# A change to a kernel

A Trainium2 kernel in Tile. Each change is traced through the code before it is run; then its result is given, and at the end why.

## The kernel

This version passes the check below.

~~~python
from contextlib import ExitStack
import concourse.bass as bass
import concourse.tile as tile
from concourse import mybir
from concourse.masks import make_identity
from concourse._compat import with_exitstack
F32 = mybir.dt.float32
BF16 = mybir.dt.bfloat16
AF = mybir.ActivationFunctionType
ALU = mybir.AluOpType
AX = mybir.AxisListType
P = 128
T = 512
NST = 16
NTAP = 4
RANK = 8
GROUP = 16
HEAD = 64
@with_exitstack
def kernel_body(
    ctx: ExitStack,
    tc: tile.TileContext,
    x: bass.AP,
    norm_g: bass.AP,
    norm_b: bass.AP,
    in_w: bass.AP,
    conv_w: bass.AP,
    conv_b: bass.AP,
    xp_w: bass.AP,
    dt_w: bass.AP,
    dt_b: bass.AP,
    a_log: bass.AP,
    d_par: bass.AP,
    op_w: bass.AP,
    proj_w: bass.AP,
    proj_b: bass.AP,
    skip: bass.AP,
    wqk: bass.AP,
    wv: bass.AP,
    b_qkv: bass.AP,
    w_out: bass.AP,
    b_out: bass.AP,
    out: bass.AP,
):
    nc = tc.nc
    B, C, L = x.shape
    NC = C // P
    NT = L // T
    DI = conv_b.shape[0]
    NH = DI // P
    SUB = T // P
    LANE = 32
    CUT = T - T // 4
    BLK = 32
    KS = P // BLK
    NQ = NST // KS
    NJ = P // BLK
    const = ctx.enter_context(tc.tile_pool(name="const", bufs=1))
    small = ctx.enter_context(tc.tile_pool(name="small", bufs=2))
    wk = ctx.enter_context(tc.tile_pool(name="wk", bufs=2))
    LEAD = 2
    dram = ctx.enter_context(tc.tile_pool(name="dram", bufs=2, space=bass.MemoryType.DRAM))
    ps_y = ctx.enter_context(tc.tile_pool(name="ps_y", bufs=1, space=bass.MemoryType.PSUM))
    ps_c = ctx.enter_context(tc.tile_pool(name="ps_c", bufs=1, space=bass.MemoryType.PSUM))
    ps_d = ctx.enter_context(tc.tile_pool(name="ps_d", bufs=LEAD, space=bass.MemoryType.PSUM))
    ps_w = ctx.enter_context(tc.tile_pool(name="ps_w", bufs=4, space=bass.MemoryType.PSUM))
    held, now, due = [0], [None], []
    def work_bank(name, behind=1):
        held[0] += behind
        return ps_w.tile([P, T], F32, tag="w", name=name)
    def free(n=1):
        held[0] -= n
    def later(n, what):
        done = []
        def both():
            what()
            done.append(True)
        if now[0] is None:
            both()
        else:
            due.append((now[0] + n, both))
        return done
    def until(*done):
        while not all(done):
            yield "wait"
    def pause(n):
        return until(later(n, lambda: None))
    def room(when="wait"):
        while now[0] is not None and held[0] >= limit[0]:
            yield when
    limit, norming = [0], []
    def cols(v, b):
        return v[b].rearrange("(c p) l -> p c l", p=P)
    def mm(out_, lhsT, rhs, abreast=1, **how):
        work["mm"] += (0.25 if rhs.dtype == BF16 else 1.0) * rhs.shape[-1] / T / abreast
        nc.tensor.matmul(out_, lhsT, rhs, **how)
    work = {"mm": 0.0}
    def no_tile(spare=0):
        return now[0] is not None and held_x[0] + spare >= TILES
    def new_tile(name):
        held_x[0] += 1
        return wk.tile([P, NC, T], F32, tag="x", name=name, bufs=TILES)
    def load_now(src, name):
        xt = new_tile(name)
        nc.sync.dma_start(xt, src)
        return xt
    def load(src, name):
        while no_tile():
            yield "wait"
        return load_now(src, name)
    TILES = 3
    held_x = [0]
    def free_x():
        held_x[0] -= 1
    def load_x(b, t, why):
        return load(cols(x, b)[:, :, t * T : (t + 1) * T], f"x{why}_{b}_{t}")
    ident = const.tile([P, P], F32, tag="ident", name="ident")
    make_identity(nc, ident)
    ones = const.tile([P, LANE], F32, tag="ones", name="ones")
    nc.vector.memset(ones, 1.0)
    mean = const.tile([P, 1], F32, tag="mean", name="mean")
    nc.vector.memset(mean, 0.0)
    for i in range(NC):
        nc.vector.memset(mean[i * LANE : i * LANE + 1, :], 1.0 / C)
    grp = const.tile([P, P // GROUP, GROUP], F32, tag="grp", name="grp")
    nc.gpsimd.memset(grp, 1.0 / GROUP)
    nc.gpsimd.affine_select(
        out=grp, in_=grp, compare_op=ALU.is_ge, fill=0.0, base=0,
        pattern=[[-GROUP, P // GROUP], [0, GROUP]], channel_multiplier=1,
    )
    nc.gpsimd.affine_select(
        out=grp, in_=grp, compare_op=ALU.is_ge, fill=0.0, base=GROUP - 1,
        pattern=[[GROUP, P // GROUP], [0, GROUP]], channel_multiplier=-1,
    )
    grp = grp.rearrange("p g i -> p (g i)")
    sel = const.tile([P, NQ, KS, BLK], BF16, tag="sel", name="sel")
    nc.vector.memset(sel, 0.0)
    for i in range(1, 4):
        r = slice(i * LANE, (i + 1) * LANE)
        nc.vector.tensor_copy(
            sel[r].rearrange("p q k i -> p (q k) i"),
            ident[r, i * LANE : i * LANE + NST].unsqueeze(2).to_broadcast([LANE, NST, BLK]),
        )
    sel = sel.rearrange("p q k i -> p q (k i)")
    minus = const.tile([P, P], BF16, tag="minus", name="minus")
    nc.vector.memset(minus, 0.0)
    nc.vector.tensor_scalar(minus[2 * LANE :, :], ident[2 * LANE :, :], -1.0, None, ALU.mult)
    fold = const.tile([P, BLK], F32, tag="fold", name="fold")
    for k in range(KS):
        r = slice(k * BLK, (k + 1) * BLK)
        nc.vector.tensor_copy(fold[r, :], ident[r, r])
    eps = const.tile([P, 1], F32, tag="eps", name="eps")
    nc.vector.memset(eps, 1e-5)
    mhalf = const.tile([P, NC], F32, tag="mhalf", name="mhalf")
    nc.vector.memset(mhalf, -0.5)
    def column(v, n, name):
        t = const.tile([P, n], F32, tag=name, name=name)
        nc.scalar.dma_start(t, v.rearrange("(c p) -> p c", p=P))
        return t
    def rows(v, t, queue=nc.scalar):
        queue.dma_start(t, v.rearrange("(c p) f -> p c f", p=P))
        return t
    def const_rows(v, name):
        return rows(v, const.tile([P, v.shape[0] // P, v.shape[1]], F32, tag=name, name=name))
    w_cv = const.tile([P, NTAP, DI], F32, tag="w_cv", name="w_cv")
    w_x = wk.tile([P, DI], F32, tag="bx", name="w_x", bufs=3)
    nc.scalar.dma_start(w_x, in_w[:, 0:DI])
    conv_bc = wk.tile([P, NTAP, DI], F32, tag="h", name="conv_bc", bufs=2)
    nc.scalar.dma_start(conv_bc, conv_w.partition_broadcast(P))
    nc.vector.tensor_tensor(w_cv, conv_bc, w_x.unsqueeze(1).to_broadcast([P, NTAP, DI]), ALU.mult)
    w_z = const.tile([P, DI], F32, tag="w_z", name="w_z")
    nc.scalar.dma_start(w_z, in_w[:, DI : 2 * DI])
    cb = column(conv_b, NH, "cb")
    w_xp = const.tile([P, NH, P], F32, tag="w_xp", name="w_xp")
    nc.vector.memset(w_xp, 0.0)
    for i in range(1, 4):
        nc.scalar.dma_start(
            w_xp[:, :, i * LANE : i * LANE + NST],
            xp_w[:, RANK + NST : RANK + 2 * NST].rearrange("(c p) f -> p c f", p=P),
        )
    nc.scalar.dma_start(
        w_xp[:, :, 0 : RANK + NST],
        xp_w[:, 0 : RANK + NST].rearrange("(c p) f -> p c f", p=P),
    )
    nc.scalar.dma_start(
        w_xp[:, :, LANE + NST : LANE + NST + RANK], xp_w[:, 0:RANK].rearrange("(c p) f -> p c f", p=P)
    )
    w_dt = const.tile([NH * LANE, P], F32, tag="w_dt", name="w_dt")
    nc.vector.memset(w_dt, 0.0)
    for e in range(NH):
        r = e * (LANE + NST)
        nc.scalar.dma_start(w_dt[r : r + RANK, :], dt_w[:, e * P : (e + 1) * P])
    dtb = column(dt_b, NH, "dtb")
    dpar = column(d_par, NH, "dpar")
    dg = const.tile([P, NH, P], F32, tag="dg", name="dg")
    for e in range(NH):
        nc.vector.tensor_scalar(dg[:, e, :], ident, dpar[:, e : e + 1], None, ALU.mult)
    g_sb = column(norm_g, NC, "g_sb")
    b_sb = column(norm_b, NC, "b_sb")
    skd = ident
    a_sb = rows(a_log, wk.tile([P, NH, NST], F32, tag="sq", name="a_sb", bufs=4))
    w_op = const_rows(op_w, "w_op")
    sk = const.tile([P, 1], F32, tag="sk", name="sk")
    nc.scalar.dma_start(sk, skip.partition_broadcast(P))
    w_pr = const_rows(proj_w, "w_pr")
    pb = column(proj_b, NC, "pb")
    w_qk = const_rows(wqk, "w_qk")
    bqk = const.tile([P, 2 * C], BF16, tag="bqk", name="bqk")
    b_all = wk.tile([P, 2 * C], F32, tag="bx", name="b_all", bufs=3)
    nc.scalar.dma_start(b_all, b_qkv[0 : 2 * C].partition_broadcast(P))
    bv = column(b_qkv[2 * C : 3 * C], NC, "bv")
    bo = column(b_out, NC, "bo")
    nc.vector.tensor_copy(bqk, b_all)
    for i in (2, 3):
        r = slice(i * LANE, P)
        nc.vector.tensor_tensor(b_all[r, :], b_all[r, :], bqk[r, :], ALU.subtract)
        nc.vector.tensor_copy(bqk[r, :], b_all[r, :])
    a_k = wk.tile([P, NH, KS, NQ], F32, tag="sq", name="a_k", bufs=4)
    nc.scalar.activation(a_k, a_sb.rearrange("p e (q k) -> p e k q", k=KS), AF.Exp)
    nc.vector.tensor_scalar(a_k, a_k, -1.0, None, ALU.mult)
    a_t = const.tile([P, NH, NJ, NQ], F32, tag="a_t", name="a_t")
    for k in range(KS):
        for j in range(NJ):
            nc.sync.dma_start(
                a_t[k * BLK : (k + 1) * BLK, :, j, :], a_k[j * BLK : (j + 1) * BLK, :, k, :]
            )
    nc.vector.tensor_scalar(skd, ident, sk, None, ALU.mult)
    for o in range(NC):
        pw = work_bank(f"pw_{o}")
        for c in range(NC):
            mm(
                pw[:, 0:1], w_pr[:, c, o * P : (o + 1) * P], b_sb[:, c : c + 1],
                start=(c == 0), stop=(c == NC - 1),
            )
        nc.vector.tensor_tensor(pb[:, o : o + 1], pb[:, o : o + 1], pw[:, 0:1], ALU.add)
    for c in range(NC):
        nc.vector.tensor_scalar(w_pr[:, c, :], w_pr[:, c, :], g_sb[:, c : c + 1], None, ALU.mult)
    def stats_tile(name):
        return small.tile([P, NC, NT, 6], F32, tag="stats", name=name)
    def stats_end(stats, name):
        mv = small.tile([P, NC, 2], F32, tag="mv", name=f"mv_{name}")
        for c in range(NC):
            nc.vector.bn_aggr(mv[:, c, :], stats[:, c, :, :].rearrange("p t s -> p (t s)"))
        cm = small.tile([P, NC], F32, tag="cm", name=f"cm_{name}")
        nc.vector.tensor_copy(cm, mv[:, :, 0])
        pm = work_bank(f"pm_{name}")
        mm(pm[:, 0:NC], grp, cm, start=True, stop=True)
        gm = small.tile([P, NC], F32, tag="gm", name=f"gm_{name}")
        nc.vector.tensor_copy(gm, pm[:, 0:NC])
        dev = small.tile([P, NC], F32, tag="dev", name=f"dev_{name}")
        nc.vector.tensor_tensor(dev, cm, gm, ALU.subtract)
        nc.vector.tensor_tensor(dev, dev, dev, ALU.mult)
        nc.vector.tensor_tensor(dev, dev, mv[:, :, 1], ALU.add)
        pv = work_bank(f"pv_{name}")
        mm(pv[:, 0:NC], grp, dev, start=True, stop=True)
        gr = small.tile([P, NC], F32, tag="gr", name=f"gr_{name}", bufs=4)
        nc.vector.tensor_scalar(gr, pv[:, 0:NC], 1e-5, None, ALU.add)
        free(2)
        nc.gpsimd.tensor_tensor(gr, gr, mhalf, ALU.pow)
        off = small.tile([P, NC], F32, tag="off", name=f"off_{name}", bufs=4)
        ngm = small.tile([P, NC], F32, tag="ngm", name=f"ngm_{name}", bufs=4)
        nc.vector.tensor_scalar(ngm, gm, -1.0, None, ALU.mult)
        nc.vector.tensor_tensor(off, ngm, gr, ALU.mult)
        return gr, off, ngm
    def group_norm(dst, xt, norm):
        gr, off, _ = norm
        for c in range(NC):
            nc.scalar.activation(
                dst[:, c, :], xt[:, c, :], AF.Identity,
                bias=off[:, c : c + 1], scale=gr[:, c : c + 1],
            )
            if c == 1:
                yield "free"
        yield
    def bc(v, n):
        return v.unsqueeze(1).to_broadcast([P, n, v.shape[-1]])
    def layer_norm(v, name, gained):
        def means(parts, what, when):
            yield from room()
            sums = work_bank(f"{what}_sums_{name}")
            for c in range(NC):
                mm(
                    sums[c * LANE : (c + 1) * LANE, :], ones, parts[c],
                    start=True, stop=True, abreast=NC,
                )
            got = wk.tile([P, T], F32, tag="sq", name=f"{what}_got_{name}", bufs=4)
            def take():
                nc.scalar.copy(got, sums)
                free()
            copied = later(2, take)
            yield
            yield from until(copied)
            yield when
            yield from room(when)
            bank = work_bank(f"{what}_{name}")
            mm(bank, mean.to_broadcast([P, P]), got, start=True, stop=True)
            return bank
        while norming:
            yield "wait"
        norming.append(name)
        mu = yield from means([v[:, c, :] for c in range(NC)], "mu", "one ahead")
        yield "wide"
        nc.vector.tensor_tensor(v, v, bc(mu, NC), ALU.subtract)
        free()
        yield "free"
        sqs = []
        for c in range(NC):
            sqs.append(wk.tile([P, T], F32, tag="sq", name=f"sq_{name}_{c}", bufs=4))
            nc.scalar.activation(sqs[c], v[:, c, :], AF.Square)
            if c == 1:
                yield "free"
        var = yield from means(sqs, "var", "two ahead")
        rs = wk.tile([P, T], F32, tag="sq", name=f"rs_{name}", bufs=4)
        def root():
            nc.scalar.activation(rs, var, AF.Ln, bias=eps)
            nc.scalar.activation(var, rs, AF.Exp, scale=-0.5)
        rooted = later(2, root)
        yield
        yield from until(rooted)
        yield "wide"
        nc.vector.tensor_tensor(v, v, bc(var, NC), ALU.mult)
        free()
        norming.clear()
        yield
        if gained:
            for c in range(NC):
                nc.scalar.activation(
                    v[:, c, :], v[:, c, :], AF.Identity,
                    bias=b_sb[:, c : c + 1], scale=g_sb[:, c : c + 1],
                )
                if c % 2:
                    yield "free"
    def normed(xn, pad, prev_pad, b, t, norm):
        body = xn[:, :, NTAP - 1 : NTAP - 1 + T]
        nc.sync.dma_start(body, cols(x, b)[:, :, t * T : (t + 1) * T])
        yield "free"
        if prev_pad is None:
            nc.gpsimd.memset(xn[:, :, 0 : NTAP - 1], 0.0)
        else:
            nc.gpsimd.tensor_copy(xn[:, :, 0 : NTAP - 1], prev_pad)
        yield from group_norm(body, body, norm)
        yield from layer_norm(body, f"a_{b}_{t}", True)
        nc.gpsimd.tensor_copy(pad, xn[:, :, T : T + NTAP - 1])
    def projected(ym, stats, x1, b, t):
        nm = f"{b}_{t}"
        yield from layer_norm(ym, f"b_{nm}", False)
        while no_tile():
            yield "wait"
        xt = new_tile(f"xr_{nm}")
        taken = []
        def take(o, pp):
            nc.scalar.activation(xt[:, o, :], pp, AF.Identity, bias=pb[:, o : o + 1])
            free()
        for o in range(NC):
            yield from room()
            pp = work_bank(f"pp_{nm}_{o}")
            for c in range(NC):
                mm(
                    pp, w_pr[:, c, o * P : (o + 1) * P], ym[:, c, :],
                    start=(c == 0), stop=(c == NC - 1),
                )
                if c == 1:
                    yield "more"
            taken.append(later(2, lambda o=o, pp=pp: take(o, pp)))
            yield
        yield from until(*taken)
        nc.gpsimd.dma_start(xt, cols(x, b)[:, :, t * T : (t + 1) * T], accum_op=ALU.add)
        yield from pause(4)
        for o in range(NC):
            nc.vector.bn_stats(stats[:, o, t, :], xt[:, o, :])
            if o % 2:
                yield
        nc.sync.dma_start(x1, xt)
        later(2, free_x)
    def inputs(f, xn, c, nm):
        xz = f["xz"] = wk.tile([P, 2, NH, T], F32, tag="xz", name=f"xz_{nm}", bufs=3)
        pc = [None] * NH
        def taps(e, ks):
            for k in ks:
                mm(
                    pc[e], w_cv[:, k, e * P : (e + 1) * P], xn[:, c, k : k + T],
                    start=(k == 0), stop=(k == NTAP - 1),
                )
        def take(e):
            nc.scalar.activation(xz[:, 0, e, :], pc[e], AF.Identity, bias=cb[:, e : e + 1])
        for e in range(NH):
            pc[e] = work_bank(f"pc_{nm}_{e}", 0)
            taps(e, range(NTAP // 2))
            yield
            taps(e, range(NTAP // 2, NTAP))
            later(2, lambda e=e: take(e))
            yield
        for e in range(NH):
            pz = work_bank(f"pz_{nm}_{e}", 0)
            mm(
                pz, w_z[:, e * P : (e + 1) * P], xn[:, c, NTAP - 1 : NTAP - 1 + T],
                start=True, stop=True,
            )
            later(2, lambda e=e, pz=pz: nc.scalar.copy(xz[:, 1, e, :], pz))
            yield
    def time_banks(f, nm):
        f["pt"] = [work_bank(f"pt_{nm}_{e}", 0) for e in range(NH)]
        for e in range(NH):
            r = slice(e * LANE, (e + 1) * LANE)
            mm(f["pt"][e], w_dt[r, :], f["dtr"][r, :], start=True, stop=True, abreast=NH)
    def time_steps(f, nm):
        for e in range(NH):
            nc.scalar.activation(
                f["both"][:, 0, e, :], f["pt"][e], AF.Softplus, bias=dtb[:, e : e + 1]
            )
    def to_rows(f, v, nm):
        if v:
            nc.gpsimd.tensor_tensor(f["both"][:, 1], f["both"][:, 0], f["xz"][:, 0], ALU.mult)
        d_rows = dram.tile([P, NH, T], F32, tag=f"d_rows{v}", name=f"d_rows{v}_{nm}")
        nc.sync.dma_start(d_rows, f["both"][:, v])
        f["d_rows", v] = d_rows
    def spread(f, e, nm):
        d = wk.tile([P, 2, NJ, T], F32, tag="d_all", name=f"d_all_{nm}_{e}")
        for v in range(2):
            src = f["d_rows", v].rearrange("(j i) e t -> i e j t", i=BLK)[:, e]
            for k in range(KS):
                nc.sync.dma_start(d[k * BLK : (k + 1) * BLK, v], src)
        f["d_all", e] = d
    def mixers(f, nm):
        pd = work_bank(f"pd_{nm}", 0)
        for e in range(NH):
            mm(pd, w_xp[:, e, :], f["xz"][:, 0, e, :], start=(e == 0), stop=(e == NH - 1))
        yield
        f["both"] = wk.tile([P, 2, NH, T], F32, tag="dt", name=f"dt_{nm}", bufs=1)
        dtr = f["dtr"] = f["both"][0 : 2 * LANE, 1, NH - 1, :]
        nc.scalar.copy(dtr, pd[0 : 2 * LANE, :])
        b_rows = f["b_rows"] = dram.tile([NST, T], F32, tag="b_rows", name=f"b_rows_{nm}", bufs=3)
        nc.sync.dma_start(b_rows, dtr[RANK : RANK + NST, :])
        c_rows = f["c_rows"] = dram.tile(
            [NST, T - CUT], F32, tag="c_rows", name=f"c_rows_{nm}", bufs=3
        )
        nc.sync.dma_start(c_rows, dtr[LANE : LANE + NST, CUT:])
        parts = f["parts"] = wk.tile([P, CUT], BF16, tag="parts", name=f"parts_{nm}", bufs=3)
        nc.scalar.copy(parts, pd[:, :CUT])
        for i in (2, 3):
            yield
            mm(pd[:, :CUT], minus, parts, start=False, stop=True, skip_group_check=True)
            yield
            nc.scalar.copy(parts[i * LANE :, :], pd[i * LANE :, :CUT])
    JJ = NJ // 2
    SLOTS = NH * NQ * JJ
    AWAY = (2, 10)
    BEHIND = [s + 1 for s in AWAY]
    def place(g):
        n, r = divmod(g, SLOTS)
        e, r = divmod(r, NQ * JJ)
        return n, e, *divmod(r, JJ)
    b_all, c_all, c_sb, dAs, bxs, hs, ys = {}, {}, {}, {}, {}, {}, {}
    def for_states(dst, rows_, q):
        for k in range(KS):
            nc.sync.dma_start(
                dst[k * BLK : (k + 1) * BLK, :], rows_[q * KS + k, :].partition_broadcast(BLK)
            )
    def b_row(g):
        n, e, q, _ = place(g)
        b_all[g // JJ] = wk.tile([P, T], F32, tag="b_all", name=f"b_all_{g}", bufs=3)
        for_states(b_all[g // JJ], fs[n]["b_rows"], q)
    def c_tail(g):
        n, e, q, _ = place(g)
        c_sb[g // JJ] = wk.tile([P, T - CUT], F32, tag="c_sb", name=f"c_sb_{g}", bufs=2)
        for_states(c_sb[g // JJ], fs[n]["c_rows"], q)
    def c_row(g):
        n, e, q, _ = place(g)
        got = ps_c.tile([P, CUT], F32, tag="c", name=f"c_all_{g}")
        mm(got, sel[:, q, :], fs[n]["parts"], start=True, stop=True)
        c_all[g // JJ] = got
    def decay(k):
        n, e, q, jj = place(k // 2)
        j = jj * 2 + k % 2
        dAs[k] = ps_d.tile([P, T], F32, tag="dA", name=f"dA_{k}")
        nc.scalar.activation(
            dAs[k], fs[n]["d_all", e][:, 0, j, :], AF.Exp, scale=a_t[:, e, j, q : q + 1]
        )
    def drive(g):
        n, e, q, jj = place(g)
        bxs[g] = wk.tile([P, 2, T], F32, tag="bx", name=f"bx_{g}", bufs=3)
        nc.gpsimd.tensor_tensor(
            bxs[g], fs[n]["d_all", e][:, 1, jj * 2 : jj * 2 + 2, :], bc(b_all[g // JJ], 2), ALU.mult
        )
    def slot(g, last, after):
        n, e, q, jj = place(g)
        b, t, c = steps[n]
        if g + 2 < last:
            drive(g + 2)
        if jj == 0:
            if g + 3 * JJ < last:
                b_row(g + 3 * JJ)
            hs[g // JJ] = wk.tile([P, NJ, T], F32, tag="h", name=f"h_{g}", bufs=2)
        elif g + 1 < last:
            c_tail(g + 1)
        h = hs[g // JJ]
        for i in range(2):
            j = jj * 2 + i
            nc.vector.tensor_tensor_scan(
                h[:, j, :], dAs.pop(2 * g + i), bxs[g][:, i, :],
                0.0 if t == 0 else st[:, c, e, q, j : j + 1], ALU.mult, ALU.add,
            )
            if 2 * g + i + LEAD < 2 * last:
                decay(2 * g + i + LEAD)
            if i == 0 and g and (g - 1) % SLOTS not in BEHIND:
                product(g - 1, last)
        del bxs[g]
        if jj == JJ - 1:
            nc.gpsimd.tensor_copy(st[:, c, e, q, :], h[:, :, T - 1])
            nc.gpsimd.tensor_tensor(
                h[:, :, CUT:], h[:, :, CUT:], bc(c_sb.pop(g // JJ), NJ), ALU.mult
            )
        if g % SLOTS in BEHIND:
            product(g, last)
        after()
    def product(g, last):
        _, _, _, jj = place(g)
        own = hs[g // JJ][:, jj * 2 : jj * 2 + 2, :CUT]
        nc.vector.tensor_tensor(own, own, bc(c_all[g // JJ], 2), ALU.mult)
        if jj == JJ - 1:
            if g + 1 < last:
                c_row(g + 1)
            fold_states(g)
    def fold_states(g):
        n, e, q, _ = place(g)
        if q == 0:
            ys[n, e] = ps_y.tile([P, T], F32, tag="y", name=f"y_{n}_{e}")
            mm(ys[n, e], dg[:, e, :], fs[n]["xz"][:, 0, e, :], start=True, stop=False)
        h = hs.pop(g // JJ)
        for j in range(NJ):
            mm(
                ys[n, e][j * BLK : (j + 1) * BLK, :], fold, h[:, j, :],
                start=False, stop=(q == NQ - 1), abreast=NJ,
            )
    def take_y(f, n, e):
        nc.scalar.copy(f["xz"][:, 0, e, :], ys.pop((n, e)))
    def gate(f, e):
        nc.gpsimd.tensor_tensor(
            f["xz"][:, 1, e, :], f["xz"][:, 1, e, :], f["xz"][:, 0, e, :], ALU.mult
        )
    def out_proj(f, xn, c, nm):
        po = f["po"] = work_bank(f"po_{nm}", 0)
        mm(po, skd, xn[:, c, NTAP - 1 : NTAP - 1 + T], start=True, stop=False)
        for e in range(NH):
            mm(po, w_op[:, e, :], f["xz"][:, 1, e, :], start=False, stop=(e == NH - 1))
    def with_skip(f, xn, c):
        nc.scalar.copy(xn[:, c, NTAP - 1 : NTAP - 1 + T], f["po"])
    def stats0(stats, b):
        for t in range(NT):
            xt = yield from load_x(b, t, "s")
            yield
            for c in range(NC):
                nc.vector.bn_stats(stats[:, c, t, :], xt[:, c, :])
                if c == NC - 1:
                    later(1, free_x)
                if c % 2:
                    yield "wait" if c == NC - 1 else None
    def attention(b, x1s, stats):
        both = wk.tile([P, NC, C], F32, tag="m3", name=f"kq_{b}", bufs=1)
        kq = both[:, 0, 0 : C // 2].rearrange("p (c d) -> p c d", c=NC)
        tiles = {}
        def fetch(t, why, spare=1):
            if t < NT and t not in tiles and not no_tile(spare):
                x1 = load_now(x1s[t], f"x{why}_{b}_{t}")
                tiles[t] = x1, pause(2)
        def fetched(t, why):
            fetch(t, why)
            while t not in tiles:
                yield "wait"
                fetch(t, why, 0)
            x1, landing = tiles.pop(t)
            yield from landing
            return x1
        qk, ready = {}, {}
        def relu(i, pq):
            nc.scalar.activation(qk[i], pq, AF.Relu)
            free()
        def add(pk, first):
            if first:
                nc.vector.tensor_copy(kq, pk)
            else:
                nc.vector.tensor_tensor(kq, pk, kq, ALU.add)
            free()
        def sums(v):
            yield from until(ready.pop(2 * v), ready.pop(2 * v + 1))
            yield from room()
            q, k = qk.pop(2 * v), qk.pop(2 * v + 1)
            pk = work_bank(f"pk_{b}_{v}")[:, 0 : C // 2].rearrange("p (c d) -> p c d", c=NC)
            for p in range(NC):
                for i in range(P // HEAD):
                    r = slice(p * P + i * HEAD, p * P + (i + 1) * HEAD)
                    mm(
                        pk[i * HEAD : (i + 1) * HEAD, p, :], q[:, r], k[:, r],
                        start=(p == 0), stop=(p == NC - 1), skip_group_check=True,
                    )
            return later(2, lambda: add(pk, v == 0))
        fetch(0, "a")
        yield
        norm = stats_end(stats, f"b{b}")
        yield
        for v in range(NT * SUB):
            t, u = divmod(v, SUB)
            if u == 0:
                gn = yield from fetched(t, "a")
                yield "free"
                yield from group_norm(gn, gn, norm)
            for j in range(2):
                yield from room()
                i = 2 * v + j
                pq = work_bank(f"pq_{b}_{i}")
                mm(
                    pq, sel[:, 0, 0:1].to_broadcast([P, P]), bqk[:, j * C : (j + 1) * C],
                    start=True, stop=False,
                )
                for c in range(NC):
                    mm(
                        pq, gn[:, c, u * P : (u + 1) * P], w_qk[:, c, j * C : (j + 1) * C],
                        start=False, stop=(c == NC - 1),
                    )
                    if c == 1:
                        yield "more"
                qk[i] = both[:, 1 + i % 3, :]
                ready[i] = later(2, lambda i=i, pq=pq: relu(i, pq))
                if u:
                    fetch(t + 1, "a")
                if (u, j) == (SUB - 1, 1):
                    later(1, free_x)
                yield
                if v and j == 0:
                    yield from sums(v - 1)
                    yield
        added = yield from sums(NT * SUB - 1)
        yield
        yield from until(added)
        m2 = yield from load(w_out.rearrange("(c p) f -> p c f", p=P), f"w_o_{b}")
        w_v = yield from load(wv.rearrange("(c p) f -> p c f", p=P), f"w_v_{b}")
        kqn = wk.tile([P, NC, P], F32, tag="res", name=f"kqn_{b}", bufs=1)
        nc.gpsimd.memset(kqn, 0.0)
        nrm = small.tile([P, NC], F32, tag="nrm", name=f"nrm_{b}")
        nc.vector.tensor_reduce(nrm, kq, AX.X, ALU.add)
        nc.vector.tensor_scalar(nrm, nrm, 1e-6, None, ALU.add)
        nc.vector.reciprocal(nrm, nrm)
        for i in range(P // HEAD):
            r = slice(i * HEAD, (i + 1) * HEAD)
            nc.vector.tensor_tensor(
                kqn[r, :, r], kq[r, :, :],
                nrm[r, :].unsqueeze(2).to_broadcast([HEAD, NC, HEAD]), ALU.mult,
            )
        yield
        taken = []
        def take2(p, pm):
            nc.scalar.copy(m2[:, p, :], pm)
            free()
        for p in range(NC):
            yield from room()
            pm = work_bank(f"pm2_{b}_{p}")
            mm(pm, kqn[:, p, :], m2[:, p, :], start=True, stop=True)
            taken.append(later(2, lambda p=p, pm=pm: take2(p, pm)))
            yield
        yield from until(*taken)
        gr, _, ngm = norm
        m3 = wk.tile([P, NC, C], F32, tag="m3", name=f"m3_{b}", bufs=1)
        taken = []
        def take3(m, pm):
            nc.scalar.activation(m3[:, m, :], pm, AF.Copy, scale=gr[:, m : m + 1])
            free()
        for m in range(NC):
            yield from room()
            pm = work_bank(f"pm3_{b}_{m}")
            for p in range(NC):
                mm(
                    pm, w_v[:, p, m * P : (m + 1) * P], m2[:, p, :],
                    start=(p == 0), stop=(p == NC - 1),
                )
                if p == 1:
                    yield "more"
            taken.append(later(2, lambda m=m, pm=pm: take3(m, pm)))
            yield
        yield from until(*taken)
        fetch(0, "b")
        ob = small.tile([P, NC], F32, tag="ob", name=f"ob_{b}")
        taken = []
        def offset(o, pm):
            nc.vector.tensor_tensor(ob[:, o : o + 1], pm[:, 0:1], bo[:, o : o + 1], ALU.add)
            free()
        for o in range(NC):
            yield from room()
            pm = work_bank(f"pob_{b}_{o}")
            for p in range(NC):
                mm(
                    pm[:, 0:1], m2[:, p, o * P : (o + 1) * P], bv[:, p : p + 1],
                    start=(p == 0), stop=False,
                )
            for m in range(NC):
                mm(
                    pm[:, 0:1], m3[:, m, o * P : (o + 1) * P], ngm[:, m : m + 1],
                    start=False, stop=(m == NC - 1),
                )
            taken.append(later(2, lambda o=o, pm=pm: offset(o, pm)))
            yield
        yield from until(*taken)
        free_x()
        free_x()
        for o in range(NC):
            for k in range(P // BLK):
                r = slice(k * BLK, (k + 1) * BLK)
                v = m3[r, o, o * P + k * BLK : o * P + (k + 1) * BLK]
                nc.vector.tensor_tensor(v, v, fold[r, :], ALU.add)
        def store(t, o, pp):
            res = wk.tile([P, T], F32, tag="res", name=f"res_{b}_{t}_{o}", bufs=1)
            nc.scalar.activation(res, pp, AF.Identity, bias=ob[:, o : o + 1])
            nc.sync.dma_start(cols(out, b)[:, o, t * T : (t + 1) * T], res)
            free()
        for t in range(NT):
            x1 = yield from fetched(t, "b")
            for o in range(NC):
                yield from room()
                pp = work_bank(f"pr_{b}_{t}_{o}")
                for m in range(NC):
                    mm(
                        pp, m3[:, m, o * P : (o + 1) * P], x1[:, m, :],
                        start=(m == 0), stop=(m == NC - 1),
                    )
                    if m == 1:
                        yield "more"
                later(2, lambda t=t, o=o, pp=pp: store(t, o, pp))
                fetch(t + 1, "b")
                if o == NC - 1:
                    later(1, free_x)
                yield
    steps = [(b, t, c) for b in range(B) for t in range(NT) for c in range(NC)]
    N = len(steps)
    names = [f"{b}_{t}_{c}" for b, t, c in steps]
    fs = [{} for _ in steps]
    xn, pads = {}, {}
    norms, stats1, x1s = {}, {}, {}
    st = const.tile([P, NC, NH, NQ, NJ], F32, tag="st", name="st")
    def run(pieces):
        for _ in pieces:
            pass
    def input_norm(b):
        stats = stats_tile(f"st0_{b}")
        yield from stats0(stats, b)
        norms[b] = stats_end(stats, f"a{b}")
        yield
    def tile_norm(b, t):
        xn[b, t] = wk.tile([P, NC, NTAP - 1 + T], F32, tag="xn", name=f"xn_{b}_{t}", bufs=3)
        pads[b, t] = small.tile([P, NC, NTAP - 1], F32, tag="pad", name=f"pad_{b}_{t}")
        yield from normed(
            xn[b, t], pads[b, t], pads[b, t - 1] if t else None, b, t, norms[b]
        )
    def leave(b, t):
        if t == 0:
            stats1[b] = stats_tile(f"st1_{b}")
            x1s[b] = [
                dram.tile([P, NC, T], F32, tag="x1", name=f"x1_{b}_{i}", bufs=3 * NT)
                for i in range(NT)
            ]
        ym = xn[b, t][:, :, NTAP - 1 : NTAP - 1 + T]
        yield from projected(ym, stats1[b], x1s[b][t], b, t)
        if t == NT - 1:
            add_to(rest, attention(b, x1s[b], stats1[b]))
    def step_inputs(n):
        b, t, c = steps[n]
        return inputs(fs[n], xn[b, t], c, names[n])
    def silu(n):
        nc.scalar.activation(fs[n]["xz"], fs[n]["xz"], AF.Silu)
    ahead, late, rest, light = [], [], [], []
    def add_to(queue, pieces):
        queue.append([pieces, None])
    ANYWHERE = ("wide", "one ahead", "two ahead")
    def one(queue, may=ANYWHERE):
        while queue:
            if queue[0][1] not in (None, "wait", "more", "free") and queue[0][1] not in may:
                return False
            queue[0][1] = next(queue[0][0], queue)
            if queue[0][1] is not queue:
                return queue[0][1] != "wait"
            queue.pop(0)
        return False
    run(input_norm(0))
    run(tile_norm(0, 0))
    run(step_inputs(0))
    silu(0)
    run(mixers(fs[0], names[0]))
    b_row(0)
    c_tail(0)
    time_banks(fs[0], names[0])
    time_steps(fs[0], names[0])
    for v in range(2):
        to_rows(fs[0], v, names[0])
    spread(fs[0], 0, names[0])
    for g in range(JJ, 3 * JJ, JJ):
        b_row(g)
    c_row(0)
    for g in range(2):
        drive(g)
    run(step_inputs(1))
    silu(1)
    run(mixers(fs[1], names[1]))
    nc.scalar.preload_act_table_set("natural_log_exp_and_others")
    for k in range(LEAD):
        decay(k)
    with tc.manual_schedule():
        credit, seen, mix, held[0], held_x[0] = 0.0, work["mm"], iter(()), 0, 0
        for n, (b, t, c) in enumerate(steps):
            f, nm = fs[n], names[n]
            before = fs[n - 1] if n else None
            nxt = fs[n + 1] if n + 1 < N else None
            front = step_inputs(n + 2) if n + 2 < N else iter(())
            last_mix, mix = mix, mixers(fs[n + 2], names[n + 2]) if n + 2 < N else iter(())
            if c == 0 and (t + 1 < NT or b + 1 < B):
                add_to(ahead, tile_norm(b, t + 1) if t + 1 < NT else tile_norm(b + 1, 0))
            if c == 0 and t == 0 and b + 1 < B:
                add_to(light, input_norm(b + 1))
            assert c != 2 or not ahead
            for s in range(SLOTS):
                def after():
                    nonlocal credit, seen
                    now[0] = n * SLOTS + s
                    for what in [w for at, w in due if at <= now[0]]:
                        what()
                    due[:] = [d for d in due if d[0] > now[0]]
                    if s == 0 and before is not None:
                        take_y(before, n - 1, 1)
                    if s == SLOTS // 2:
                        take_y(f, n, 0)
                    if s < 1:
                        next(last_mix, None)
                    if s == 1:
                        spread(f, 1, nm)
                        if before is not None:
                            gate(before, 1)
                        if nxt is not None:
                            time_banks(nxt, names[n + 1])
                    if s == 2 and nxt is not None:
                        nc.scalar.preload_act_table_set("softplus")
                        time_steps(nxt, names[n + 1])
                        nc.scalar.preload_act_table_set("natural_log_exp_and_others")
                    if s == 5 and before is not None:
                        pb_, pt_, pc_ = steps[n - 1]
                        with_skip(before, xn[pb_, pt_], pc_)
                        if pc_ == NC - 1:
                            add_to(late, leave(pb_, pt_))
                    if s in (2, 4, 5, 6, 7, 8):
                        next(front, None)
                    if s == 3 and nxt is not None:
                        to_rows(nxt, 0, names[n + 1])
                        to_rows(nxt, 1, names[n + 1])
                    if s == 3 and before is not None:
                        pb_, pt_, pc_ = steps[n - 1]
                        out_proj(before, xn[pb_, pt_], pc_, names[n - 1])
                    if s == 9:
                        gate(f, 0)
                        if nxt is not None:
                            spread(nxt, 0, names[n + 1])
                    if s == 10 and n + 2 < N:
                        silu(n + 2)
                        nc.scalar.preload_act_table_set("natural_log_exp_and_others")
                    if s >= 11:
                        next(mix, None)
                    may = [
                        what for k, what in ((0, "wide"), (1, "one ahead"), (2, "two ahead"))
                        if any(a - 2 * k <= s <= a - k for a in AWAY) or (k == 2 and s >= SLOTS - 2)
                    ]
                    if light and light[0][1] == "wait" or s in AWAY and not any(
                        q and q[0][1] == "wide" for q in (ahead, late)
                    ):
                        one(light)
                    limit[0] = 3 if 9 <= s < 13 else 2
                    credit = min(credit + 3.5 - (work["mm"] - seen), 2.6)
                    busy = False
                    for queue in (ahead, late, rest):
                        kind = queue[0][1] if queue else None
                        if queue is ahead or kind == "free" or credit > 0 or kind == "more" and not busy:
                            start = work["mm"]
                            one(queue, ANYWHERE if queue is ahead and (c, s) > (1, 4) else may)
                            credit -= work["mm"] - start
                            busy = busy or work["mm"] - start > 1
                    seen = work["mm"]
                slot(n * SLOTS + s, N * SLOTS, after)
            fs[n - 1].clear() if n else None
        product(N * SLOTS - 1, N * SLOTS)
        now[0] = None
        for _, what in due:
            what()
    take_y(fs[N - 1], N - 1, 1)
    gate(fs[N - 1], 1)
    out_proj(fs[N - 1], xn[B - 1, NT - 1], NC - 1, names[N - 1])
    with_skip(fs[N - 1], xn[B - 1, NT - 1], NC - 1)
    add_to(late, leave(B - 1, NT - 1))
    while late or rest:
        one(late) or one(rest)
def kernel(**inputs):
    import numpy as _np
    import concourse.bacc as _bacc
    import concourse.tile as _tile
    from concourse import mybir as _mybir
    from concourse.bass_utils import run_bass_kernel_spmd as _run
    a = {k: _np.asarray(v) for k, v in inputs.items()}
    x = a["x"]
    n_b, n_c, hh, ww = x.shape
    l0 = {k[8:]: v for k, v in a.items() if k.startswith("L0_conv_")}
    l1 = {k[8:]: v for k, v in a.items() if k.startswith("L1_conv_")}
    heads = n_c // HEAD
    laid = {
        "x": x.reshape(n_b, n_c, hh * ww),
        "norm_g": l0["norm_g"],
        "norm_b": l0["norm_b"],
        "in_w": l0["in_proj_w"].T,
        "conv_w": l0["conv_w"].T,
        "conv_b": l0["conv_b"],
        "xp_w": l0["x_proj_w"].T,
        "dt_w": l0["dt_proj_w"].T,
        "dt_b": l0["dt_proj_b"],
        "a_log": l0["A_log"],
        "d_par": l0["D_param"],
        "op_w": l0["out_proj_w"].T,
        "proj_w": l0["proj_w"].T,
        "proj_b": l0["proj_b"],
        "skip": l0["skip_scale"],
        "wqk": l1["w_qkv"][: 2 * n_c].T,
        "wv": l1["w_qkv"][2 * n_c :],
        "b_qkv": l1["b_qkv"],
        "w_out": l1["w_out"].reshape(n_c, HEAD, heads).transpose(2, 1, 0).reshape(n_c, n_c),
        "b_out": l1["b_out"],
    }
    nc = _bacc.Bacc("TRN2", target_bir_lowering=False, num_devices=1)
    arrays, args = {}, []
    for name, v in laid.items():
        v = _np.ascontiguousarray(v)
        arrays[f"in_{name}_dram"] = v
        args.append(
            nc.dram_tensor(f"in_{name}_dram", v.shape, _mybir.dt.from_np(v.dtype), kind="ExternalInput").ap()
        )
    args.append(
        nc.dram_tensor("out_0_dram", (n_b, n_c, hh * ww), _mybir.dt.from_np(_np.dtype("float32")), kind="ExternalOutput").ap()
    )
    with _tile.TileContext(nc) as tc:
        kernel_body(tc, *args)
    r = _run(nc, [arrays], core_ids=[0])
    return r.results[0]["out_0_dram"].reshape(n_b, n_c, hh, ww)
~~~

## The check

Each version is built for the chip and then run in the instruction-level simulator with its race detector on. The run must end, and the outputs must be finite and agree with the reference within bounds. A version can fail by a data race, a semaphore race, a deadlock, NaN or inf, wrong values, a read of memory that it has not written, or a refusal by the build. The simulator fills memory that was never written with NaN and refuses most reads of bytes that still belong to an earlier tile. Tile gives a tile its slot at its first write; tiles of one tag take their slots in the order in which the code first writes them, while other ready work may be reordered; a deadlock over slots is found when the kernel is built. The race detector takes semaphore waits and drains, with what follows from them, as order. Queue order serves between TensorE's matmuls and transposes, except in the row-tile case below; on another engine it does not order a compute instruction's write after an earlier compute instruction's read, whatever the distance. It also counts as data races, when nothing orders them, two engines on one PSUM bank and 32-partition quadrant, reads included; two matmuls from different row tiles of one tiling mode into one bank and quadrant; and two Pool instructions in which different Q7 cores both read or both write the same 16 partitions, the cores being counted from each operand's start partition. A wait on an engine's compute instruction covers its earlier compute instructions. Most reads of SBUF or PSUM bytes last written under another tensor's name are refused, padding included.

## Change 1, to the kernel above

~~~diff
--- before.py
+++ after.py
@@ -58,12 +58,12 @@
     const = ctx.enter_context(tc.tile_pool(name="const", bufs=1))
     small = ctx.enter_context(tc.tile_pool(name="small", bufs=2))
     wk = ctx.enter_context(tc.tile_pool(name="wk", bufs=2))
-    LEAD = 2
+    LEAD = 3
     dram = ctx.enter_context(tc.tile_pool(name="dram", bufs=2, space=bass.MemoryType.DRAM))
     ps_y = ctx.enter_context(tc.tile_pool(name="ps_y", bufs=1, space=bass.MemoryType.PSUM))
     ps_c = ctx.enter_context(tc.tile_pool(name="ps_c", bufs=1, space=bass.MemoryType.PSUM))
     ps_d = ctx.enter_context(tc.tile_pool(name="ps_d", bufs=LEAD, space=bass.MemoryType.PSUM))
-    ps_w = ctx.enter_context(tc.tile_pool(name="ps_w", bufs=4, space=bass.MemoryType.PSUM))
+    ps_w = ctx.enter_context(tc.tile_pool(name="ps_w", bufs=3, space=bass.MemoryType.PSUM))
     held, now, due = [0], [None], []
     def work_bank(name, behind=1):
         held[0] += behind
@@ -243,6 +243,7 @@
             nc.vector.bn_aggr(mv[:, c, :], stats[:, c, :, :].rearrange("p t s -> p (t s)"))
         cm = small.tile([P, NC], F32, tag="cm", name=f"cm_{name}")
         nc.vector.tensor_copy(cm, mv[:, :, 0])
+        yield from room()
         pm = work_bank(f"pm_{name}")
         mm(pm[:, 0:NC], grp, cm, start=True, stop=True)
         gm = small.tile([P, NC], F32, tag="gm", name=f"gm_{name}")
@@ -251,11 +252,11 @@
         nc.vector.tensor_tensor(dev, cm, gm, ALU.subtract)
         nc.vector.tensor_tensor(dev, dev, dev, ALU.mult)
         nc.vector.tensor_tensor(dev, dev, mv[:, :, 1], ALU.add)
-        pv = work_bank(f"pv_{name}")
-        mm(pv[:, 0:NC], grp, dev, start=True, stop=True)
+        pv = pm[:, NC : 2 * NC]
+        mm(pv, grp, dev, start=True, stop=True)
         gr = small.tile([P, NC], F32, tag="gr", name=f"gr_{name}", bufs=4)
-        nc.vector.tensor_scalar(gr, pv[:, 0:NC], 1e-5, None, ALU.add)
-        free(2)
+        nc.vector.tensor_scalar(gr, pv, 1e-5, None, ALU.add)
+        free()
         nc.gpsimd.tensor_tensor(gr, gr, mhalf, ALU.pow)
         off = small.tile([P, NC], F32, tag="off", name=f"off_{name}", bufs=4)
         ngm = small.tile([P, NC], F32, tag="ngm", name=f"ngm_{name}", bufs=4)
@@ -287,7 +288,7 @@
             def take():
                 nc.scalar.copy(got, sums)
                 free()
-            copied = later(2, take)
+            copied = later(1, take)
             yield
             yield from until(copied)
             yield when
@@ -314,7 +315,7 @@
         def root():
             nc.scalar.activation(rs, var, AF.Ln, bias=eps)
             nc.scalar.activation(var, rs, AF.Exp, scale=-0.5)
-        rooted = later(2, root)
+        rooted = later(1, root)
         yield
         yield from until(rooted)
         yield "wide"
@@ -361,7 +362,7 @@
                 )
                 if c == 1:
                     yield "more"
-            taken.append(later(2, lambda o=o, pp=pp: take(o, pp)))
+            taken.append(later(1, lambda o=o, pp=pp: take(o, pp)))
             yield
         yield from until(*taken)
         nc.gpsimd.dma_start(xt, cols(x, b)[:, :, t * T : (t + 1) * T], accum_op=ALU.add)
@@ -388,7 +389,7 @@
             taps(e, range(NTAP // 2))
             yield
             taps(e, range(NTAP // 2, NTAP))
-            later(2, lambda e=e: take(e))
+            later(1, lambda e=e: take(e))
             yield
         for e in range(NH):
             pz = work_bank(f"pz_{nm}_{e}", 0)
@@ -396,7 +397,7 @@
                 pz, w_z[:, e * P : (e + 1) * P], xn[:, c, NTAP - 1 : NTAP - 1 + T],
                 start=True, stop=True,
             )
-            later(2, lambda e=e, pz=pz: nc.scalar.copy(xz[:, 1, e, :], pz))
+            later(1, lambda e=e, pz=pz: nc.scalar.copy(xz[:, 1, e, :], pz))
             yield
     def time_banks(f, nm):
         f["pt"] = [work_bank(f"pt_{nm}_{e}", 0) for e in range(NH)]
@@ -593,10 +594,10 @@
                         pk[i * HEAD : (i + 1) * HEAD, p, :], q[:, r], k[:, r],
                         start=(p == 0), stop=(p == NC - 1), skip_group_check=True,
                     )
-            return later(2, lambda: add(pk, v == 0))
+            return later(1, lambda: add(pk, v == 0))
         fetch(0, "a")
         yield
-        norm = stats_end(stats, f"b{b}")
+        norm = yield from stats_end(stats, f"b{b}")
         yield
         for v in range(NT * SUB):
             t, u = divmod(v, SUB)
@@ -620,7 +621,7 @@
                     if c == 1:
                         yield "more"
                 qk[i] = both[:, 1 + i % 3, :]
-                ready[i] = later(2, lambda i=i, pq=pq: relu(i, pq))
+                ready[i] = later(1, lambda i=i, pq=pq: relu(i, pq))
                 if u:
                     fetch(t + 1, "a")
                 if (u, j) == (SUB - 1, 1):
@@ -655,7 +656,7 @@
             yield from room()
             pm = work_bank(f"pm2_{b}_{p}")
             mm(pm, kqn[:, p, :], m2[:, p, :], start=True, stop=True)
-            taken.append(later(2, lambda p=p, pm=pm: take2(p, pm)))
+            taken.append(later(1, lambda p=p, pm=pm: take2(p, pm)))
             yield
         yield from until(*taken)
         gr, _, ngm = norm
@@ -674,7 +675,7 @@
                 )
                 if p == 1:
                     yield "more"
-            taken.append(later(2, lambda m=m, pm=pm: take3(m, pm)))
+            taken.append(later(1, lambda m=m, pm=pm: take3(m, pm)))
             yield
         yield from until(*taken)
         fetch(0, "b")
@@ -696,7 +697,7 @@
                     pm[:, 0:1], m3[:, m, o * P : (o + 1) * P], ngm[:, m : m + 1],
                     start=False, stop=(m == NC - 1),
                 )
-            taken.append(later(2, lambda o=o, pm=pm: offset(o, pm)))
+            taken.append(later(1, lambda o=o, pm=pm: offset(o, pm)))
             yield
         yield from until(*taken)
         free_x()
@@ -723,7 +724,7 @@
                     )
                     if m == 1:
                         yield "more"
-                later(2, lambda t=t, o=o, pp=pp: store(t, o, pp))
+                later(1, lambda t=t, o=o, pp=pp: store(t, o, pp))
                 fetch(t + 1, "b")
                 if o == NC - 1:
                     later(1, free_x)
@@ -741,7 +742,7 @@
     def input_norm(b):
         stats = stats_tile(f"st0_{b}")
         yield from stats0(stats, b)
-        norms[b] = stats_end(stats, f"a{b}")
+        norms[b] = yield from stats_end(stats, f"a{b}")
         yield
     def tile_norm(b, t):
         xn[b, t] = wk.tile([P, NC, NTAP - 1 + T], F32, tag="xn", name=f"xn_{b}_{t}", bufs=3)
@@ -825,7 +826,7 @@
                         take_y(before, n - 1, 1)
                     if s == SLOTS // 2:
                         take_y(f, n, 0)
-                    if s < 1:
+                    if s < 2:
                         next(last_mix, None)
                     if s == 1:
                         spread(f, 1, nm)
@@ -837,7 +838,7 @@
                         nc.scalar.preload_act_table_set("softplus")
                         time_steps(nxt, names[n + 1])
                         nc.scalar.preload_act_table_set("natural_log_exp_and_others")
-                    if s == 5 and before is not None:
+                    if s == 4 and before is not None:
                         pb_, pt_, pc_ = steps[n - 1]
                         with_skip(before, xn[pb_, pt_], pc_)
                         if pc_ == NC - 1:
@@ -857,7 +858,7 @@
                     if s == 10 and n + 2 < N:
                         silu(n + 2)
                         nc.scalar.preload_act_table_set("natural_log_exp_and_others")
-                    if s >= 11:
+                    if s >= 12:
                         next(mix, None)
                     may = [
                         what for k, what in ((0, "wide"), (1, "one ahead"), (2, "two ahead"))
@@ -867,7 +868,7 @@
                         q and q[0][1] == "wide" for q in (ahead, late)
                     ):
                         one(light)
-                    limit[0] = 3 if 9 <= s < 13 else 2
+                    limit[0] = 1 if s in (SLOTS - 1, 0, 1, 2, 3) else 2
                     credit = min(credit + 3.5 - (work["mm"] - seen), 2.6)
                     busy = False
                     for queue in (ahead, late, rest):
~~~

### Trace

1. The hunks, in order.
- `LEAD = 3`: `ps_d` (tag `dA`) gets 3 banks and `decay` runs three ahead. `ps_w` (tag `w`) drops to 3 banks.
- `stats_end`: gains `yield from room()`; `pv` becomes columns `NC:2*NC` of `pm`; one `free()`.
- Every `later(2, …)` that empties a `w` bank becomes `later(1, …)`.
- Both callers of `stats_end` use `yield from`.
- `mixers` pieces run at s = 12..15, 0, 1 instead of 11..15, 0.
- `with_skip` and `leave` move from s = 5 to s = 4.
- `limit[0]` is 1 at s = 15, 0, 1, 2, 3 and 2 elsewhere.

2. Constants and PSUM space. `take_y` uses e = 0, 1, so NH = 2. With NQ = 4 and JJ = 2, SLOTS = 16, which fits `s == 10` and `s >= 12`. C = 512 gives NC = 4. The Trainium skill, "PSUM — Partial Sum Buffer", gives 8 banks of 2 KiB per partition. The pools take 1 + 1 + 3 + 3 = 8 banks, 16384 of 16384 bytes.

3. `LEAD = 3`. The prologue writes `dA_0..2`. In `slot`, scan k pops `dA_k` before `decay(k + 3)` is written, so k+1..k+3 are live: three tiles in three slots. The furthest reach is i = 1, k = 2g+4, which is slot g+2.
- Does `d_all` exist then? e = 1 is first needed at s = 6, and `spread(f, 1)` ran at s = 1. The next step's e = 0 is needed at s = 14, spread at s = 9.
- The last trip is cut by `2*g + i + LEAD < 2*last`.

4. `mixers` has six pieces: `pd` matmuls, copies, `minus` matmul, copy, matmul, copy. Four calls at s = 12..15 plus two at s = 0, 1 make six, so `parts` is completed.
- `both` (bufs 1) of n+2 is first written at s = 13; the previous one was last read by `to_rows` at s = 3.
- `dtr` is read at s = 1 of the next step, `b_rows` at its s = 10, and `c_row` reads `parts` from s = 0 of the step after. Each read follows its writer.
- The last `mix` starts at n = N−3 and ends at N−2.

5. Uncounted `w` banks (`behind=0`) at each slot:
- s = 12..0: `pd`, one bank.
- s = 1: `next(last_mix)` makes the last read of `pd` above the `time_banks` line, then two `pt` banks.
- s = 2: `time_steps` reads both, then `pc[0]` opens; one bank.
- s = 3: `pc[0]` and `po`, two banks.
- s = 4: `with_skip` reads `po`; one bank.
- s = 5..8: `due` runs first in `after()`, so `pc[0]`, `pc[1]` and `pz` 0 are read at s = 5, 7, 8 before the next bank opens; one bank.
- s = 9..11: none.
With three slots, `held` may be 2 where one bank is uncounted and must be at most 1 at s = 1 and s = 3.

6. Can two counted banks from s = 14 survive to s = 1? At s = 15 and 0, `room` opens a bank only at `held == 0`. Holders without a `later` are the `mu` or `var` bank awaiting "wide" (one at a time, by `norming`) and half-done "more" groups.
- `var` plus one "more" group: `ahead` does no matmul at s = 15, so `busy` is false. The group finishes and is freed at s = 0.
- `late` and `rest` both at "more": `late` finishes at s = 15 and may set `busy`. At s = 0 it stalls in `room`, `rest` finishes, and its `due` entry runs at s = 1 ahead of `time_banks`.
In both cases `held` ≤ 1 at s = 1, and limit 1 keeps it there through s = 3. The peak is 3.

7. `one(light)` runs before `limit[0]` is updated, so it sees the previous slot's limit. At s = 1 and 3 that limit is 1: two uncounted banks plus `pm`. At s = 15 it is 2: `pd`, one held bank and `pm`. `pm` is opened and freed in one piece, so the total stays at 3. A "wait" from `room` is retried every slot through `light[0][1] == "wait"`.

8. `pv` inside `pm`'s bank. The second matmul has `start=True`. The same skill page says this flag clears written-bits over the bank, not data, and warns against two open groups in a bank. The first group is a single finished matmul. The VectorE read into `gm` precedes the second matmul by data: `dev` needs `gm`, and the matmul needs `dev`. `tensor_scalar(gr, pv, …)` reads columns 4..7, all written by that matmul under `pm`'s name, with one PSUM input. One `work_bank` matches one `free()`.

9. `assert c != 2 or not ahead`, run by hand for `ahead`.
- c = 0: load s = 0, group norm s = 1, 2, `norming` taken and sums at s = 3 (s = 4 if a bank is held), before `late` joins at s = 4. Then `mu` at s = 8, subtract s = 10, squares s = 11, 12, `var` at s = 14, root s = 15.
- c = 1: multiply s = 2, gains s = 3, 4, pad s = 5.
That leaves ten slots spare, with `ANYWHERE` open after (1, 4).

10. `late` gets `norming` at c = 1, s = 2, and with credit finishes its norm near c = 2, s = 2. Eight projection pieces follow. Its `xn` slot (bufs 3) is not wanted until s = 0 of the next tile. The margin depends on `credit` and on NT, and the shape of `x` is not printed.

11. Earlier drains and their targets.
- `relu(2v)` overwrites `qk[2v−3]`, read by `sums(v−2)`. `relu(2v+1)` overwrites `qk[2v−2]`, whose `sums(v−1)` is written before that `pq` opens.
- `got` (tag `sq`, bufs 4) is first written one slot after the matmuls that read all four `sqs`.
- `xz` of n+2 is first written at s = 5; `xz` of n−1 was last read by `out_proj` at s = 3.
- `root` runs at the head of `after()`, with the Ln/Exp set restored at s = 2 and 10.

12. `with_skip` at s = 4 overwrites channel c of `xn` after `out_proj` read it at s = 3, and `po` carries that dependency. `front` at s = 4 reads another channel. After the loop, `due` is flushed, `later` acts at once, and `po` joins at most two held banks.

13. Weighing. No fault was followed to a failure. The riskiest new access is the pair of `pt` banks at s = 1 in a three-slot pool. It is closed by `limit[0] = 1 if s in (SLOTS - 1, 0, 1, 2, 3)` and by `next(last_mix, None)` standing above `time_banks`. The remaining possibility is a slot deadlock at build time if credit delays `late` beyond the estimate in step 10. The version is expected to pass.

Verdict before the run: it passes the check (chance of passing: 77 in 100).

### Result

The version passed the check. It also gave the right result on a Trainium2 chip.

## Why change 1 passed

A near version deadlocked:

~~~text
DeadlockException: Deadlock detected!
Tile mu_sums_a_3_2_43533 (needed by I-43534, InstMatmult from kernel.py::96) is waiting for a slot of tag 'w' of pool 'ps_w' (bufs=3); all of that tag's slots are held by pc_3_1_2_0_43492, po_3_0_3_43529, pq_2_5_43497.
Tile bx_1609_43603 (needed by I-43604, InstTensorTensor from kernel.py::482) is waiting for a slot of tag 'bx' of pool 'wk' (bufs=3); all of that tag's slots are held by bx_1606_43541, bx_1607_43560, bx_1608_43580.
Tile b_all_1614_43637 (needed by I-43638, InstDMACopy from kernel.py::456) is waiting for a slot of tag 'b_all' of pool 'wk' (bufs=3); all of that tag's slots are held by b_all_1608_43465, b_all_1610_43543, b_all_1612_43582.
[cut]
~~~

From that version to this one:

~~~diff
--- before.py
+++ after.py
@@ -244,4 +244,5 @@
         cm = small.tile([P, NC], F32, tag="cm", name=f"cm_{name}")
         nc.vector.tensor_copy(cm, mv[:, :, 0])
+        yield from room()
         pm = work_bank(f"pm_{name}")
         mm(pm[:, 0:NC], grp, cm, start=True, stop=True)
@@ -252,9 +253,9 @@
         nc.vector.tensor_tensor(dev, dev, dev, ALU.mult)
         nc.vector.tensor_tensor(dev, dev, mv[:, :, 1], ALU.add)
-        pv = work_bank(f"pv_{name}")
-        mm(pv[:, 0:NC], grp, dev, start=True, stop=True)
+        pv = pm[:, NC : 2 * NC]
+        mm(pv, grp, dev, start=True, stop=True)
         gr = small.tile([P, NC], F32, tag="gr", name=f"gr_{name}", bufs=4)
-        nc.vector.tensor_scalar(gr, pv[:, 0:NC], 1e-5, None, ALU.add)
-        free(2)
+        nc.vector.tensor_scalar(gr, pv, 1e-5, None, ALU.add)
+        free()
         nc.gpsimd.tensor_tensor(gr, gr, mhalf, ALU.pow)
         off = small.tile([P, NC], F32, tag="off", name=f"off_{name}", bufs=4)
@@ -597,5 +598,5 @@
         fetch(0, "a")
         yield
-        norm = stats_end(stats, f"b{b}")
+        norm = yield from stats_end(stats, f"b{b}")
         yield
         for v in range(NT * SUB):
@@ -742,5 +743,5 @@
         stats = stats_tile(f"st0_{b}")
         yield from stats0(stats, b)
-        norms[b] = stats_end(stats, f"a{b}")
+        norms[b] = yield from stats_end(stats, f"a{b}")
         yield
     def tile_norm(b, t):
@@ -868,6 +869,6 @@
                     ):
                         one(light)
-                    limit[0] = 1 if s in (SLOTS - 1, 0, 1, 2) else 2
-                    credit = min(credit + 3.7 - (work["mm"] - seen), 2.6)
+                    limit[0] = 1 if s in (SLOTS - 1, 0, 1, 2, 3) else 2
+                    credit = min(credit + 3.5 - (work["mm"] - seen), 2.6)
                     busy = False
                     for queue in (ahead, late, rest):
~~~

The place most likely to break is the three-slot tag `w` at s = 3. Two banks that `held` does not count are live there: `pc[0]`, opened by `next(front, None)` at s = 2, and `po`, opened by `out_proj` at s = 3. Both use `behind=0`, so only one counted bank fits.

The near version's message shows that state. `mu_sums_a_3_2` waits for a `w` slot held by `pc_3_1_2_0`, `po_3_0_3` and `pq_2_5`. That is step (3, 1, 0): `front` is n+2, `po` is n−1, and `ahead` holds `tile_norm(3, 2)`. Its limit tuple lacked 3, so `room` let `sums` open with `held` at 1, as a fourth bank. The releasing reads (`with_skip` at s = 4, `take(0)` at s = 5, and the `relu` of `pq_2_5`) are written later under `tc.manual_schedule()`. The cycle likely closes through them; the message is cut. The `bx` and `b_all` waits are likely downstream. Tile found the deadlock while building, so no program existed.

Here `limit[0] = 1 if s in (SLOTS - 1, 0, 1, 2, 3) else 2` makes `room` yield at s = 3 until `held` is 0. The rule comes from the code and the message: counted plus uncounted live banks must not exceed `bufs=3`. The credit (3.7 against 3.5) and `stats_end` also differ, though neither `pm` nor `pv` is among the holders named; no version that changes only the limit is shown.

The trace in hindsight. The deciding steps were 5 and 6. Step 5 counted `pc[0]` and `po` at s = 3 and required `held` at most 1 there. Step 6 closed it with limit 1 through s = 3. Step 13 named the `pt` pair at s = 1 as riskiest, while the near version broke at s = 3, under the same `limit[0]` line.

Step 11 is right in "`xz` of n+2 is first written at s = 5". With `later(1, …)`, `take(0)` is queued at s = 4 and runs at s = 5, so that value holds; 

Step 10 rested on an estimate of credit and the unprinted NT. The pass settles that doubt and the assert of step 9.

To carry over. When a PSUM pool loses a buffer under a hand-kept counter, list slot by slot the banks opened outside the counter (`behind=0`) and where each is last read. Check that the limit plus those banks never exceeds `bufs`.
